# A change to a kernel

A Trainium2 kernel in raw Bass. Each change is traced through the code before it is run; then its result is given, and at the end why.

## The inputs

The reference program's inputs, by name, type and shape:

~~~text
x: float32 [16, 128, 256]
ctx_1024: float32 [16, 128, 256]
g_xattn: float32 [1]
g_ffn: float32 [1]
L0_xattn_ln_g: float32 [256]
L0_xattn_ln_b: float32 [256]
L0_xattn_cln_g: float32 [256]
L0_xattn_cln_b: float32 [256]
L0_xattn_Wq: float32 [256, 1024]
L0_xattn_Wkv: float32 [256, 128]
L0_xattn_Wo: float32 [1024, 256]
L0_xattn_Wff1: float32 [256, 2048]
L0_xattn_Wff2: float32 [1024, 256]
L0_ffn_gate_w: float32 [8, 256]
L0_ffn_up_w: float32 [8, 256, 256]
L0_ffn_up_b: float32 [8, 256]
L0_ffn_down_w: float32 [8, 256, 256]
L0_ffn_down_b: float32 [8, 256]
L0_ffn_sh_up_w: float32 [256, 256]
L0_ffn_sh_up_b: float32 [256]
L0_ffn_sh_down_w: float32 [256, 256]
L0_ffn_sh_down_b: float32 [256]
~~~

## The kernel

This version passes the check below. Parts that the changes do not touch are left out, as marked.

~~~python
from contextlib import ExitStack
import numpy as np
import concourse.bass as bass
from concourse import mybir
F32 = mybir.dt.float32
F32R = mybir.dt.float32r
I32 = mybir.dt.int32
ALU = mybir.AluOpType
ACT = mybir.ActivationFunctionType
AX = mybir.AxisListType
P = 128
NB, D = 16, 256
H, DH = 16, 64
FF = 1024
NE, HID = 8, 256
KT = D // P
NG = NB // 2
GT = 2 * P
NU = 8
NFF = FF // P
EPS = 1e-5
NEWTON = 3
LN_STEPS = 9 + 3 * NEWTON
# ... lines 24 to 44 left out
CHUNKS_A = ["wkv", "wq0", "wq1", "ff1_0", "ff2_0", "wo_0", "ff1_1", "ff1_2", "ff2_1", "wo_1", "ff1_3"]
# ... lines 46 to 49 left out
NCA = len(CHUNKS_A)
NPOS = NE + 1
# ... lines 52 to 54 left out
NTS = NB - 2
NCH = 2 * NTS
TILES = NCH + NE - 1
WINDOW = 4
NWIN = (TILES + 1) // WINDOW
SHIFT = 3
assert (TILES - 3) % WINDOW == 0
# ... lines 62 to 74 stand in the diff
    with stack:
        def sb(name, shape, dt=F32):
            return stack.enter_context(nc.sbuf_tensor(name, shape, dt))
        def sem(name):
            return stack.enter_context(nc.semaphore(name))
# ... lines 80 to 89 left out
        stage = sb("stage", [P, 2, 1024])
        ident = sb("ident", [P, P])
# ... lines 92 to 96 left out
        gates = sb("gates", [P, 2])
        xs = sb("xs", [P, NB, D])
        ct = sb("ct", [P, 2, D])
# ... lines 100 to 106 stand in the diff
        q_t = sb("q_t", [P, 2, H // 2, GT], F32R)
        q = [q_t[:, 0], q_t[:, 1]]
        kz = [sb("kz_h", [P, 2, 2, P], F32R), sb("kz_l", [P, 2, 2, P], F32R)]
# ... lines 110 to 128 left out
        g1 = sb("g1", [P, NB])
        g2 = sb("g2", [P, NB])
        g3 = sb("g3", [P, NB])
        lg, ga = [t.rearrange("p (t e) -> p t e", t=NB) for t in (th[:, 0:P], th[:, P:2 * P])]
        gb, oh1 = [t.rearrange("p (t e) -> p t e", t=NB) for t in (u1[:, 0:P], u1[:, P:2 * P])]
        comb = uf[:, 0:NPOS * NB].rearrange("p (c t) -> p c t", c=NPOS)
        shared = weights[:, 0:2048].rearrange("p (m k n) -> p m k n", m=4, k=KT)
        experts = weights[:, 4096:]
        lo_hot = weights[:, 2048:2048 + WAVE * P].rearrange("p (n c) -> p n c", n=WAVE)
# ... lines 138 to 144 stand in the diff
        token = consts[:, 168:168 + NTS]
        slot_token = consts[:, 192:192 + TILES].bitcast(I32)
        token_slot = consts[:, 240:240 + NCH].bitcast(I32)
        window = consts[0:1, 272:272 + NWIN].bitcast(I32)
        rank = spare[:, 0:NTS * NE].rearrange("p (t e) -> p t e", e=NE)
        slots8 = spare[:, 128:128 + NCH * NE].rearrange("p (t e) -> p t e", e=NE)
# ... lines 151 to 162 stand in the diff
        norm_rows = nc.dram_tensor("norm_rows", (NTS * P, D), F32).ap()
        slot_rows = nc.dram_tensor("slot_rows", (TILES * P, D), F32).ap()
        bias_rows = nc.dram_tensor("bias_rows", (2, 2 * NE + 1, D), F32).ap()
        bank = [stack.enter_context(nc.psum_tensor(f"bank{i}", [P, 512], F32)) for i in range(8)]
        sc_ps, t_ps, pv_ps, out_ps, mix_ps = bank[0:2], bank[2], bank[3], bank[4], bank[5:8]
        up_ps, dn_ps = bank[0:4], bank[4:8]
# ... lines 169 to 171 left out
        x_in = [sem(f"x_in{g}") for g in range(NG)]
# ... lines 173 to 176 left out
        chunk_split_done = [sem(f"chunk_split_done{n}") for n in range(NCA)]
        ring_hi_done = sem("ring_hi_done")
# ... lines 179 to 191 left out
        x1norm_done = sem("x1norm_done")
# ... lines 193 to 209 left out
        wo_done = sem("wo_done")
# ... lines 211 to 218 left out
        shifted_done = sem("shifted_done")
        gexp_done = sem("gexp_done")
        bias_done = sem("bias_done")
# ... lines 222 to 227 stand in the diff
        sort_consts = sem("sort_consts")
        chosen_done = sem("chosen_done")
# ... lines 230 to 235 stand in the diff
        xg_ready = sem("xg_ready")
        tile_up_filled = sem("tile_up_filled")
# ... lines 238 to 243 left out
        y_stored = [sem(f"y_stored{i}") for i in range(4)]
# ... lines 245 to 247 left out
        silu_done = sem("silu_done")
        hh_done = sem("hh_done")
        h_ready = sem("h_ready")
        dn_filled = sem("dn_filled")
        dn_freed = sem("dn_freed")
        written = sem("written")
        block = stack.enter_context(nc.Block())
        def buffer(n):
            if n < NCA:
                i = n % NSTAGE
                return (stage[:, i, :] if i < 2 else spare[:, (i - 2) * 1024:(i - 1) * 1024]), i
            i = (n - NCA) % 4
            return (stage[:, i, :] if i < 2 else pr.rearrange("p s h n -> p (s h n)") if i == 2
                    else spare[:, 1024:2048]), i
# ... lines 262 to 275 left out
        def chunk_split(n):
            c, (src, _) = CHUNKS_A[n], buffer(n)
            i = int(c[-1])
            if c.startswith("wq"):
                return src, wq[0][:, i, :], wq[1][:, i, :]
            if c.startswith("ff1"):
                w = [t.rearrange("p k (h n) -> p (k h) n", h=2)[:, :, 256 * i:256 * i + 256] for t in wf1]
# ... lines 283 to 288 stand in the diff
                c = n - NCA
                s = s.rearrange("p (m k n) -> p m k n", m=2, k=KT)
                pair = (sh_up_w, sh_down_w) if c == 0 else (up_w[c - 1], down_w[c - 1])
                return [(s[:, m], w.rearrange("(k p) n -> p k n", p=P)) for m, w in enumerate(pair)]
# ... lines 293 to 298 left out
            if name.startswith("ff1"):
                src = Wff1.rearrange("(k p) (h n) -> p k h n", p=P, h=2)[:, :, :, 256 * i:256 * i + 256]
                dst = s.rearrange("p (k h n) -> p k h n", k=KT, h=2)
# ... lines 302 to 306 left out
        def landed(eng, n):
            eng.wait_ge(stage_full[buffer(n)[1]], stage_value(n))
        def split(eng, n):
            eng.wait_ge(chunk_split_done[n] if n < NCA else ring_ready, 1 if n < NCA else n - NCA + 1)
# ... lines 311 to 313 left out
        def _(sp):
# ... lines 315 to 317 left out
            def load_ctx(g):
                if g > 0:
                    sp.wait_ge(cnorm_done, g)
                sp.dma_start(ct[:, :, :], ctx_in[2 * g:2 * g + 2].rearrange("b p d -> p b d")
                             ).then_inc(ctx_loaded, 16)
            def load_chunk(n):
                buf = buffer(n)[1]
                before = [m for m in range(n) if buffer(m)[1] == buf]
                if before:
                    split(sp, before[-1])
                for dst, src in chunk_loads(n):
                    sp.dma_start(dst, src).then_inc(stage_full[buf], 16)
# ... lines 330 to 337 left out
            sp.wait_ge(bias_split, 2)
            for a in range(2):
                for at, r in ((0, slice(5, 5 + NE)), (NE, slice(33, 33 + NE)), (2 * NE, slice(32, 33))):
                    sp.dma_start(bias_rows[a, at:at + r.stop - r.start],
                                 xmT[a][r, 0, (NB - 2) * P:NB * P].bitcast(F32)).then_inc(bias_stored, 16)
            load_ctx(2)
            load_chunk(NCA)
            load_chunk(NCA + 1)
            for g in range(NG - 1):
                sp.wait_ge(x1norm_done, g + 1)
                sp.dma_start(norm_rows[g * GT:(g + 1) * GT].rearrange("(b p) d -> p b d", p=P), xn[:, 0:2, :]
# ... lines 349 to 363 stand in the diff
                sp.dma_start(slot_rows[t * P:(t + 1) * P], ys[:, t % 4, :]).then_inc(y_stored[t % 4], 16)
            for s in range(STEPS):
                sp.wait_ge(back_added, 2 * min(TPS * (s + 1), NTS))
                if s == STEPS - 1:
                    sp.wait_ge(dn_freed, USE_DENSE + NE)
                sp.dma_start(out[TPS * s:TPS * (s + 1)].rearrange("b p d -> p b d"), xs[:, TPS * s:TPS * (s + 1), :]
                             ).then_inc(written, 16)
            sp.wait_ge(written, 16 * STEPS)
        @block.gpsimd
        def _(pool):
            pool.memset(ident[:, :], 0.0).then_inc(ident_done, 1)
# ... lines 375 to 378 left out
            pool.dma_start(dbrow[1:NPOS, :], down_b).then_inc(dbrow_in, 16)
# ... lines 380 to 382 left out
            def split_lo(n):
                src, hi, lo = chunk_split(n)
                pool.wait_ge(chunk_hi_done, n)
                pool.tensor_tensor(lo, src, hi.bitcast(F32), ALU.subtract).then_inc(chunk_split_done[n], 1)
            def transposed_lo(dst, count, ready):
                pool.wait_ge(tfh_done, count)
                pool.tensor_tensor(dst[1][:, :, :], tf[:, :, :], dst[0][:, :, :].bitcast(F32), ALU.subtract
                                   ).then_inc(ready, 1)
            def iteration(g, first=False, last=False):
                for s in range(NU):
                    u = g * NU + s
                    pool.wait_ge(rden_done, u + 1)
                    pool.tensor_tensor(pr[:, s % 2], pr[:, s % 2],
                                       rden[:, s % 2, :].unsqueeze(2).broadcast_to((P, 4, P)),
                                       ALU.mult).then_inc(probs_ready, 1)
# ... lines 398 to 413 left out
            iteration(NG - 1, last=True)
            pool.wait_ge(xnT_ready, NG)
            pool.iota(iota_lo, [[1, P]], base=0, channel_multiplier=0, allow_small_or_imprecise_dtypes=True)
            pool.iota(iota_tile, [[1, 40]], base=0, channel_multiplier=0, allow_small_or_imprecise_dtypes=True)
# ... lines 418 to 434 stand in the diff
            pool.wait_ge(ff2_done, NG * NU)
            pool.wait_ge(wo_done, NG * NU)
            pool.memset(ones.bitcast(F32), 1.0)
            pool.memset(brow.bitcast(F32), 0.0).then_inc(brow_zeroed, 1)
            pool.memset(before.bitcast(F32), 1.0).then_inc(sort_consts, 1)
            pool.wait_ge(sort_consts, 2)
            pool.affine_select(out=before, in_=before.bitcast(F32), compare_op=ALU.is_gt, fill=0.0,
                               base=0, pattern=[[1, P]], channel_multiplier=-1).then_inc(sort_consts, 1)
# ... lines 443 to 449 stand in the diff
                pool.indirect_dma_start(rows_g[:, t % 4, :], None, norm_rows[:, :],
                                        bass.IndirectOffsetOnAxis(ap=slot_token[:, t:t + 1], axis=0)
                                        ).then_inc(gathered[t % 4], 16)
            pool.wait_ge(gT_filled, TILES)
            for i in range(4):
                pool.wait_ge(y_stored[i], 16 * len(range(i, TILES, 4)))
# ... lines 456 to 463 left out
        def _(act):
# ... lines 465 to 473 left out
            def transposed_hi(name, g, first, last, dst):
                act.wait_ge(mix_freed, mix_index(name, g, first, last) + 1)
                act.activation(dst[:, :, :], tf[:, :, :], ACT.Copy).then_inc(tfh_done, 1)
            def keys_values_hi(g, first, last):
# ... lines 478 to 486 left out
                act.activation(vv[0][:, :, :], halves(b, 2)[:, :, 0:P], ACT.Copy).then_inc(vh_done, 1)
            def queries_hi(pair, g, first, last):
                b = mix_ps[mix_bank(f"QP{pair}", g, first, last)]
                act.wait_ge(mix_filled, mix_index(f"QP{pair}", g, first, last) + 1)
                act.activation(q[0][:, 2 * pair:2 * pair + 2, :], halves(b, 2), ACT.Copy).then_inc(qh_done, 1)
            def attended_hi(u, very_first):
                act.wait_ge(pv_filled, u + 1)
                if not very_first:
                    act.wait_ge(wo_done, u)
# ... lines 496 to 500 left out
            def probs_hi(u, very_first):
# ... lines 502 to 504 left out
                act.activation(pT[0][:, :], t_ps[:, :], ACT.Copy).then_inc(pTh_done, 1)
            def iteration(g, first=False, last=False):
                for s in range(NU + 2):
# ... lines 508 to 510 left out
                    if 1 <= s <= NU:
# ... lines 512 to 514 left out
                        act.activation(uT[0][:, (s - 1) % 2, :], uf[:, :], ACT.Copy).then_inc(uh_done, 1)
# ... lines 516 to 532 left out
                    if s < NU:
# ... lines 534 to 537 left out
                        act.activation(th[:, :], b[:, GT:2 * GT], ACT.Tanh, scale=0.5).then_inc(tanh_done, 1)
# ... lines 539 to 546 left out
            def split_hi(n):
                src, hi, _ = chunk_split(n)
                landed(act, n)
                act.activation(hi, src, ACT.Copy).then_inc(chunk_hi_done, 1)
# ... lines 551 to 562 left out
            def up_bias(pos):
                act.activation(bias[:, :, :], cols[:, :, bass.ds(pos + 4, 1)], ACT.Copy).then_inc(bias_done, 1)
            def hidden_hi(step, parity, pos, n):
                act.wait_ge(bias_done, pos + 1)
                for m in range(KT):
# ... lines 568 to 570 left out
                    act.activation(hf[:, m, 0:n], up_ps[2 * parity + m][:, 0:n], ACT.Silu,
                                   bias=bias[:, m, :]).then_inc(silu_done, 1)
                    act.wait_ge(silu_done, step * KT + (m + 1))
                    if m == 0:
                        if isinstance(step, int):
                            if step >= 2:
                                act.wait_ge(dn_filled, USE_DOWN[step - 2] + 2 if step < 6 else USE_DENSE + step - 5)
                        else:
                            act.wait_ge(dn_filled, step + (USE_DENSE - 5))
                    act.activation(hh[:, parity, 0, m, 0:n], hf[:, m, 0:n], ACT.Copy).then_inc(hh_done, 1)
            act.wait_ge(cols_done, 1)
            up_bias(0)
# ... lines 583 to 591 stand in the diff
                    if not (isinstance(t, int) and t < 1):
                        act.wait_ge(tile_up_filled, t)
                    act.activation(xg[0][:, (c + 1) % 2], halves(bank[(c + 1) % 2], 4)[:, 0:2, :], ACT.Copy
                                   ).then_inc(xgh_done, 1)
                if runs(t):
                    act.wait_ge(tile_up_filled, t + 1)
# ... lines 598 to 603 stand in the diff
                        act.wait_ge(tile_down_filled, t - 2)
# ... lines 605 to 616 stand in the diff
            with act.Fori(0, NE // 2 - 1) as i:
                for j in range(2):
                    up_bias(i * 2 + (3 + j))
                    hidden_hi(i * 2 + (STEPS + 2 + j), j, i * 2 + (3 + j), GT)
        @block.vector
        def _(dve):
            def norm_step(call, k, lo, hi, g_ctx, g_x, g_x1, after):
                c = slice(lo, hi)
                if k == 0:
                    if after:
                        dve.wait_ge(*after)
                else:
                    dve.wait_ge(ln_step, ln_base(call) + k)
                if k < 3:
                    tiles = [None if g_ctx is None else [ct[:, i, :] for i in range(2)],
                             None if g_x is None else x_tiles(g_x), None if g_x1 is None else x_tiles(g_x1)][k]
                    if tiles:
                        for i, t in enumerate(tiles):
                            done = dve.bn_stats(bn[:, 2 * k + i, :], t)
                    else:
                        done = dve.memset(rt[:, c], 0.0)
                elif k == 3:
                    dve.tensor_tensor(mean[:, c], bn[:, c, 1], bn[:, c, 4], ALU.add)
                    dve.tensor_tensor(rt[:, c], bn[:, c, 1], bn[:, c, 4], ALU.subtract)
                    done = dve.tensor_tensor(var[:, c], bn[:, c, 2], bn[:, c, 5], ALU.add)
                elif k == 4:
                    done = dve.tensor_tensor(rt[:, c], rt[:, c], rt[:, c], ALU.mult)
                elif k == 5:
                    done = dve.scalar_tensor_tensor(var[:, c], rt[:, c], D / 4.0, var[:, c], ALU.mult, ALU.add)
                elif k == 6:
                    dve.tensor_scalar(mean[:, c], mean[:, c], 0.5, None, ALU.mult)
                    for at, a, b in ((slice(0, 2), 1.0, EPS), (slice(2, 4), 1.0 + EPS, EPS * EPS), (slice(4, 6), 1.0, EPS)):
                        if lo <= at.start < hi:
                            done = dve.tensor_scalar(var[:, at], var[:, at], a / D, b, ALU.mult, ALU.add)
                elif k == 7:
                    done = dve.tensor_scalar(rt[:, c].bitcast(I32), var[:, c].bitcast(I32), 1, None,
                                             ALU.logical_shift_right)
                elif k == 8:
                    done = dve.tensor_scalar(ry[:, c].bitcast(I32), rt[:, c].bitcast(I32), -1.0, float(RSQRT_GUESS),
                                             ALU.mult, ALU.add)
                elif k % 3 == 0:
                    done = dve.tensor_tensor(rt[:, c], ry[:, c], ry[:, c], ALU.mult)
                elif k % 3 == 1:
                    done = dve.scalar_tensor_tensor(rt[:, c], rt[:, c], -0.5, var[:, c], ALU.mult, ALU.mult)
                else:
                    done = dve.scalar_tensor_tensor(ry[:, c], rt[:, c], 1.5, ry[:, c], ALU.add, ALU.mult)
                done.then_inc(ln_step, 1)
            def norm_apply(call, tiles, dst, col, done):
                dve.wait_ge(ln_step, ln_base(call) + LN_STEPS)
                for i, t in enumerate(tiles):
                    last = dve.tensor_scalar(dst[:, i, :], t, mean[:, col + i:col + i + 1], ry[:, col + i:col + i + 1],
                                             ALU.subtract, ALU.mult)
                last.then_inc(done, 1)
            def x_tiles(g):
                return [xs[:, bass.ds(g * 2 + i, 1), :].rearrange("p a n -> p (a n)") for i in range(2)]
# ... lines 672 to 703 left out
            def early_lo(n):
                src, hi, lo = chunk_split(n)
# ... lines 706 to 764 left out
            def iteration(g, first=False, last=False):
# ... lines 766 to 843 left out
                dve.wait_ge(wo_done, g * NU + NU)
# ... lines 845 to 855 left out
            def link(ins):
                nonlocal links
                links += 1
                ins.then_inc(link_done, 1)
                dve.wait_ge(link_done, links)
# ... lines 861 to 865 left out
            def add_tiles(use, bank_of, t0, pos):
                dve.wait_ge(dn_filled, use + 1)
                dve.wait_ge(dn_freed, use)
                for i in range(2):
                    t = t0 + i
                    done = dve.scalar_tensor_tensor(
                        xs[:, t, :], dn_ps[bank_of % 4][:, i * D:(i + 1) * D],
                        comb[:, bass.ds(pos, 1), t:t + 1].rearrange("p a n -> p (a n)"), xs[:, t, :],
                        ALU.mult, ALU.add)
                done.then_inc(dn_freed, 1)
            def add_shared(j):
# ... lines 877 to 889 stand in the diff
            def per_tile(v, t0, t1):
                return v[:, t0:t1].unsqueeze(2).broadcast_to((P, t1 - t0, NE))
            def gate_first(t0, t1, count):
                T = slice(t0, t1)
                dve.wait_ge(gexp_done, count)
                link(dve.tensor_reduce(g2[:, T], ga[:, T, :], AX.X, ALU.add))
                link(dve.reciprocal(g3[:, T], g2[:, T]))
                link(dve.tensor_tensor(ga[:, T, :], ga[:, T, :], per_tile(g3, t0, t1), ALU.mult))
                link(dve.tensor_reduce(g1[:, T], ga[:, T, :], AX.X, ALU.max))
                link(dve.tensor_tensor(gb[:, T, :], ga[:, T, :], per_tile(g1, t0, t1), ALU.is_equal))
                link(dve.tensor_tensor(gb[:, T, :], gb[:, T, :], rio[:, T, :], ALU.mult))
                link(dve.tensor_reduce(g3[:, T], gb[:, T, :], AX.X, ALU.max))
                link(dve.tensor_tensor(oh1[:, T, :], rio[:, T, :], per_tile(g3, t0, t1), ALU.is_equal))
            def gate_second(t0, t1):
                T = slice(t0, t1)
                link(dve.scalar_tensor_tensor(lg[:, T, :], oh1[:, T, :], -2.0, ga[:, T, :], ALU.mult, ALU.add))
                link(dve.tensor_reduce(g2[:, T], lg[:, T, :], AX.X, ALU.max))
                link(dve.tensor_tensor(gb[:, T, :], lg[:, T, :], per_tile(g2, t0, t1), ALU.is_equal))
                link(dve.tensor_tensor(gb[:, T, :], gb[:, T, :], rio[:, T, :], ALU.mult))
                link(dve.tensor_reduce(g3[:, T], gb[:, T, :], AX.X, ALU.max))
                link(dve.tensor_tensor(lg[:, T, :], rio[:, T, :], per_tile(g3, t0, t1), ALU.is_equal))
            def gate_weights(t0, t1):
                T = slice(t0, t1)
                link(dve.scalar_tensor_tensor(g3[:, T], g1[:, T], 1e-20, g2[:, T], ALU.add, ALU.add))
                link(dve.reciprocal(g3[:, T], g3[:, T]))
# ... lines 915 to 921 stand in the diff
            dve.memset(chosen[:, NTS * NE:].bitcast(F32), 0.0)
            dve.tensor_tensor(chosen[:, 0:NTS * NE].rearrange("p (t e) -> p t e", e=NE), oh1[:, 0:NTS, :],
                              lg[:, 0:NTS, :], ALU.add).then_inc(chosen_done, 1)
            hidden_lo(1, 1, ST)
# ... lines 926 to 932 stand in the diff
            a8, b8, c8 = small[:, 0:NE], small[:, NE:2 * NE], small[:, 2 * NE:3 * NE]
            link(dve.tensor_scalar(a8.bitcast(I32), pos[:, NTS, :], P - 1.0, None, ALU.add))
# ... lines 935 to 943 left out
            dve.scalar_tensor_tensor(rank[:, :, :], other.unsqueeze(1).broadcast_to((P, NTS, NE)), float(P),
                                     pos[:, 0:NTS, :], ALU.mult, ALU.add).then_inc(dn_freed, 1)
            dve.wait_ge(dn_freed, USE_RANK + 1)
            dve.tensor_tensor(slots8[:, 0:NTS, :], rank[:, :, :], oh1[:, 0:NTS, :], ALU.mult)
            link(dve.tensor_tensor(slots8[:, NTS:NCH, :], rank[:, :, :], lg[:, 0:NTS, :], ALU.mult))
            fslot, ilo, ihi, flo, fhi = [small[:, 32 + 32 * i:32 + 32 * i + NCH] for i in range(5)]
            link(dve.tensor_reduce(fslot, slots8, AX.X, ALU.add))
            link(dve.tensor_copy(token_slot, fslot))
            dve.tensor_scalar(ilo.bitcast(I32), token_slot, P - 1, None, ALU.bitwise_and)
            link(dve.tensor_scalar(ihi.bitcast(I32), token_slot, 7, None, ALU.logical_shift_right))
# ... lines 954 to 971 stand in the diff
            link(dve.tensor_scalar(tile_expert, tile_expert, NE - 1.0, None, ALU.min))
            by_window = tile_expert.rearrange("p (w k) -> p w k", k=WINDOW)
            link(dve.tensor_copy(pack, by_window[:, 0:NWIN, 0]))
            for k in range(1, WINDOW + 2):
# ... lines 976 to 989 stand in the diff
                    dve.tensor_tensor(xg[1][:, (c + 1) % 2], halves(bank[(c + 1) % 2], 4)[:, 0:2, :],
                                      xg[0][:, (c + 1) % 2].bitcast(F32), ALU.subtract).then_inc(xg_ready, 1)
# ... lines 992 to 995 left out
                if runs(t - 2):
                    dve.wait_ge(tile_down_filled, t - 1)
                    b = (c + 2) % 4
                    if isinstance(t, int):
                        if t >= 6:
                            dve.wait_ge(y_stored[b], 16 * ((t - 2) // 4))
                    else:
# ... lines 1003 to 1022 stand in the diff
                    if i is None:
                        dve.wait_ge(back_in[t % 3], 32 * (t // 3 + 1))
                        at, src, w = xs[:, t, :], back(n + c), (g1, g2)[c][:, t:t + 1]
                        dve.wait_ge(back_added, n + c) if n + c else None
                    else:
                        dve.wait_ge(back_in[t], i * 32 + 32)
                        at = xs[:, bass.ds(i * 3 + t, 1), :].rearrange("p a n -> p (a n)")
                        src = xmT_t[:, bass.ds(i, 1), (n + c) * D:(n + c + 1) * D].rearrange("p a n -> p (a n)").bitcast(F32)
# ... lines 1031 to 1033 left out
                    dve.scalar_tensor_tensor(at, src, w, at, ALU.mult, ALU.add).then_inc(back_added, 1)
# ... lines 1035 to 1046 left out
        def _(pe):
# ... lines 1048 to 1062 left out
            def norm_T(name, g, first, last, gn):
# ... lines 1064 to 1066 left out
                transposes(b, xn[:, 0:2] if isx else xn[:, 2:4]).then_inc(mix_filled, 1)
# ... lines 1068 to 1090 left out
            def logits(b, g):
                for k in range(KT):
                    done = matmul3(b[:, 0:GT], [w[:, k, :] for w in gw],
                                   [t[:, k, bass.ds(g * GT, GT)] for t in xmT], k == 0, k == KT - 1)
                return done
# ... lines 1096 to 1108 left out
            def iteration(g, first=False, last=False):
# ... lines 1110 to 1112 left out
                for s in range(NU + 2):
# ... lines 1114 to 1135 left out
                    if s == 5 and not first:
                        b = mix("X1T", g, first, last)
                        pe.wait_ge(x1norm_done, g)
                        transposes(b, xn[:, 0:2]).then_inc(mix_filled, 1)
                    if s == 6 and not last:
                        norm_T("TXc", g, first, last, g + 1)
                    if s == 7 and not first:
# ... lines 1143 to 1145 left out
                        logits(b, g - 1).then_inc(mix_filled, 1)
# ... lines 1147 to 1202 left out
            with pe.Fori(1, NG - 1) as g:
                iteration(g)
            iteration(NG - 1, last=True)
# ... lines 1206 to 1217 stand in the diff
                        pe.wait_ge(silu_done, step * KT + (m - 2 * KT + 1))
                    for k in range(KT):
                        done = matmul3(up_ps[2 * parity + m][:, 0:n], [w(a, k, m * P, P) for a in range(2)],
                                       [t[:, k, tokens:tokens + n] for t in xmT], k == 0, k == KT - 1)
                    done.then_inc(up_filled, 1)
            def down(step, parity, w, bias_row, b, pair):
                for i in range(2):
                    t = 2 * pair + i
                    add_bias(b[:, i * D:(i + 1) * D], bias_row)
                    for k in range(KT):
                        done = matmul3(b[:, i * D:(i + 1) * D], [hh[:, parity, a, k, t * P:(t + 1) * P] for a in range(2)],
                                       [w(2 + a, k, 0, D) for a in range(2)], False, k == KT - 1)
                done.then_inc(dn_filled, 1)
            def shared_w(m, k, at, n):
# ... lines 1232 to 1237 left out
            def shared_up(j):
                up(j, j % 2, shared_w, j * ST, ST)
# ... lines 1240 to 1246 stand in the diff
                pe.wait_ge(h_ready, e * KT + (STEPS * KT + KT))
                down(e + STEPS, parity, expert_w(e), e * D + NE * D, down_bank(e + USE_DENSE, parity), 0)
            pe.wait_ge(exp_done, NG * NU)
            pe.wait_ge(pT_ready, NG * NU)
            pe.wait_ge(o_ready, NG * NU)
            pe.wait_ge(mix_freed, len(MIX_PRO) + len(MIX_FIRST) + (NG - 2) * len(MIX_MID) + len(MIX_LAST))
            pe.wait_ge(x1_done, NG)
            b = down_bank(USE_LT)
            for t in range(NTS):
                done = pe.transpose(b[:, t * NE:(t + 1) * NE], lgT[:, t * P:(t + 1) * P], ident[0:NE, 0:NE])
            done.then_inc(dn_filled, 1)
# ... lines 1258 to 1264 stand in the diff
            pe.wait_ge(sort_consts, 3)
            pe.wait_ge(chosen_done, 1)
            pe.matmul(b[:, 0:n], before, chosen, start=True, stop=False, skip_group_check=True)
            for d in range(1, NTS + 1):
                done = pe.matmul(b[:, d * NE:n], ones, chosen[:, 0:n - d * NE], start=False, stop=d == NTS,
                                 skip_group_check=True)
# ... lines 1271 to 1298 stand in the diff
                    if loop:
                        pe.wait_ge(gathered[g], loop[0] * 16 + 16 * ((3 + loop[1]) // 4 + 1))
                    else:
                        pe.wait_ge(gathered[g], 16 * ((t + 1) // 4 + 1))
                    b = bank[(c + 1) % 2]
# ... lines 1304 to 1309 stand in the diff
                    pe.wait_ge(xg_ready, t + 1)
                    add_bias(b, e * D)
# ... lines 1312 to 1315 left out
                if runs(t - 1):
                    pe.wait_ge(tile_silu_done, t)
                    b = bank[4 + (c + 1) % 2]
# ... lines 1319 to 1324 stand in the diff
                    pe.wait_ge(hT_ready, t - 1)
                    if not (isinstance(t, int) and t < 4):
                        pe.wait_ge(y_copied, t - 3)
                    add_bias(b, e * D + NE * D)
                    for kt in range(KT):
                        done = matmul3(b, [x[c % 2][:, kt, :] for x in hsT],
# ... lines 1331 to 1345 stand in the diff
            for e in range(2, NE):
                dense_up(e, e % 2)
# ... lines 1348 to 1366 left out
~~~

## The check

Each version is built for the chip and then run in the instruction-level simulator with its race detector on. The run must end, and the outputs must be finite and agree with the reference within bounds. A version can fail by a data race, a semaphore race, a deadlock, NaN or inf, wrong values, a read of memory that it has not written, or a refusal by the build. The simulator fills memory that was never written with NaN and refuses most reads of bytes that still belong to an earlier tile.

## Change 1, to the kernel above

~~~diff
--- before.py
+++ after.py
@@ -62,13 +62,10 @@
 TCOLS = TILES + TILES % 2
 WAVE = NTS
 USE_LT = 0
-USE_DOWN = [1, 4, 6, 12]
+USE_DOWN = [1, 4, 6, 9]
 USE_RANK = 3
 USE_X1T = 8
-USE_IDS = 9
-USE_GL = 10
-USE_LT2 = 11
-USE_DENSE = 14
+USE_DENSE = 11
 def program(nc, x, ctx_in, g_xattn, g_ffn, ln_g, ln_b, cln_g, cln_b, Wq, Wkv, Wo, Wff1, Wff2,
             gate_w, up_w, up_b, down_w, down_b, sh_up_w, sh_up_b, sh_down_w, sh_down_b, out):
     stack = ExitStack()
@@ -100,7 +97,7 @@
         xn = sb("xn", [P, 4, D])
         tf = sb("tf", [P, KT, GT])
         acts = sb("acts", [P, 9 * 512], F32R)
-        xnT, cnT, uT = [[acts[:, 512 * i:512 * (i + 1)].rearrange("p (k n) -> p k n", k=2) for i in (n, n + 1)]
+        cnT, xnT, uT = [[acts[:, 512 * i:512 * (i + 1)].rearrange("p (k n) -> p k n", k=2) for i in (n, n + 1)]
                         for n in (0, 2, 4)]
         pT = [acts[:, 512 * i:512 * (i + 1)] for i in (6, 7)]
         oT = [acts[:, 4096 + D * i:4096 + D * (i + 1)].rearrange("p (k n) -> p k n", k=2) for i in (0, 1)]
@@ -138,7 +135,7 @@
         chosen = weights[:, 4096 - (NTS + 1) * NE:4096]
         hi_hot = [t.rearrange("p a b n -> p (a b n)")[:, 0:WAVE * TCOLS].rearrange("p (n c) -> p n c", n=WAVE)
                   for t in kz]
-        brow = acts[:, 0:(2 * NE + 1) * D]
+        shared_brow, brow = acts[:, 0:D], acts[:, D:D + 2 * NE * D]
         ones, before = vv[0][:, 0, :], vv[0][:, 1, :]
         consts = tf.rearrange("p k n -> p (k n)")
         iota_lo, iota_tile = consts[:, 0:P], consts[:, P:P + 40]
@@ -151,12 +148,13 @@
         small = spare[:, 384:576]
         tile_cmp = spare[0:1, 576:576 + 40 * NE].rearrange("p (t e) -> p t e", e=NE)
         tile_expert = spare[0:1, 900:940]
+        is_tile = ct.rearrange("p a n -> p (a n)")[:, 0:WAVE * TCOLS]
         pack = spare[0:1, 940:940 + NWIN]
         rows_g = spare[:, 0:4 * D].rearrange("p (s n) -> p s n", s=4)
         xg = kz
         hs = ct
         hsT = [wkk, wv]
-        ys = xn
+        ys = stage[:, 0, :].rearrange("p (s n) -> p s n", s=4)
         last_lgT = all_rows[0:NE, :]
         hh = q_t.rearrange("p a m n -> p (a m n)").rearrange("p (s a m n) -> p s a m n", s=2, a=2, m=KT)
         hf = xn.rearrange("p a n -> p (a n)").rearrange("p (m n) -> p m n", m=KT)
@@ -222,6 +220,8 @@
         comb_done = sem("comb_done")
         bias_split = sem("bias_split")
         bias_stored = sem("bias_stored")
+        shared_zeroed = sem("shared_zeroed")
+        shared_brow_in = sem("shared_brow_in")
         brow_zeroed = sem("brow_zeroed")
         brow_in = sem("brow_in")
         rows_stored = sem("rows_stored")
@@ -230,6 +230,8 @@
         hot_done = sem("hot_done")
         wave_used = sem("wave_used")
         sorted_done = sem("sorted_done")
+        last_logits_filled = sem("last_logits_filled")
+        last_logits_copied = sem("last_logits_copied")
         gathered = [sem(f"gathered{i}") for i in range(4)]
         gT_filled = sem("gT_filled")
         xgh_done = sem("xgh_done")
@@ -283,6 +285,9 @@
                 return src.rearrange("p (k n) -> p k n", k=4), w[0], w[1]
             w = [t[:, 4 * i:4 * i + 4, :] for t in (wf2 if c.startswith("ff2") else wo)]
             return src.rearrange("p (k n) -> p k n", k=4), w[0], w[1]
+        def expert_split(c):
+            dst = shared if c == 0 else experts[:, (c - 1) * 2048:c * 2048].rearrange("p (m k n) -> p m k n", m=4, k=KT)
+            return buffer(NCA + c)[0].rearrange("p (m k n) -> p m k n", m=2, k=KT), dst
         def chunk_loads(n):
             s, _ = buffer(n)
             if n >= NCA:
@@ -349,15 +354,21 @@
                              ).then_inc(rows_stored, 16)
                 if g + 3 < NG:
                     load_ctx(g + 3)
+            sp.wait_ge(bias_stored, 16 * 6)
+            sp.wait_ge(shared_zeroed, 1)
+            for a in range(2):
+                sp.dma_start(shared_brow[32 * a:32 * a + 1, :].bitcast(F32), bias_rows[a, 2 * NE:2 * NE + 1]
+                             ).then_inc(shared_brow_in, 16)
             sp.wait_ge(pT_filled, NG * NU)
             load_chunk(NCA + 2)
-            sp.wait_ge(bias_stored, 16 * 6)
+            sp.wait_ge(dn_filled, USE_LT + 1)
+            load_chunk(NCA + 3)
+            load_chunk(NCA + 4)
             sp.wait_ge(brow_zeroed, 1)
             for a in range(2):
                 sp.dma_start(brow[32 * a:32 * a + 1, :].bitcast(F32),
-                             bias_rows[a].rearrange("(o r) d -> o (r d)", o=1)).then_inc(brow_in, 16)
-            sp.wait_ge(dn_filled, USE_LT + 1)
-            for c in range(3, NPOS):
+                             bias_rows[a, 0:2 * NE].rearrange("(o r) d -> o (r d)", o=1)).then_inc(brow_in, 16)
+            for c in range(5, NPOS):
                 load_chunk(NCA + c)
             for t in range(TILES):
                 sp.wait_ge(y_copied, t + 1)
@@ -418,17 +429,18 @@
             pool.iota(token, [[P, NTS]], base=0, channel_multiplier=1, allow_small_or_imprecise_dtypes=True
                       ).then_inc(sort_consts, 1)
             def split_expert(c):
-                src = buffer(NCA + c)[0].rearrange("p (m k n) -> p m k n", m=2, k=KT)
-                dst = shared if c == 0 else experts[:, (c - 1) * 2048:c * 2048].rearrange(
-                    "p (m k n) -> p m k n", m=4, k=KT)
+                src, dst = expert_split(c)
                 landed(pool, NCA + c)
-                for m in range(2):
-                    pool.tensor_scalar(dst[:, 2 * m], src[:, m], 1.0, None, ALU.mult).then_inc(ring_hi_done, 1)
-                pool.wait_ge(ring_hi_done, 2 * c + 2)
+                if c < 2:
+                    for m in range(2):
+                        done = pool.tensor_scalar(dst[:, 2 * m], src[:, m], 1.0, None, ALU.mult)
+                    done.then_inc(ring_hi_done, 1)
+                pool.wait_ge(ring_hi_done, c + 1)
                 for m in range(2):
                     done = pool.tensor_tensor(dst[:, 2 * m + 1], src[:, m], dst[:, 2 * m].bitcast(F32), ALU.subtract)
                 done.then_inc(ring_ready, 1)
             pool.wait_ge(mix_filled, mix_index("QP3", NG - 1, False, True) + 1)
+            pool.memset(shared_brow.bitcast(F32), 0.0).then_inc(shared_zeroed, 1)
             split_expert(0)
             pool.wait_ge(mix_filled, mix_index("FF7", NG - 1, False, True) + 1)
             split_expert(1)
@@ -443,7 +455,7 @@
             for c in range(2, NPOS):
                 split_expert(c)
             pool.wait_ge(rows_stored, 16 * (NG - 1))
-            pool.wait_ge(dn_freed, USE_IDS + 1)
+            pool.wait_ge(sorted_done, 1)
             for t in range(TILES):
                 if t >= 4:
                     pool.wait_ge(gT_filled, t - 3)
@@ -583,9 +595,21 @@
             act.wait_ge(shifted_done, 1)
             act.activation(ga[:, 0:NTS, :], gb[:, 0:NTS, :], ACT.Exp).then_inc(gexp_done, 1)
             act.wait_ge(rows_stored, 16 * (NG - 1))
+            def expert_hi(c):
+                src, dst = expert_split(c)
+                landed(act, NCA + c)
+                act.activation(dst[:, 0::2], src, ACT.Copy).then_inc(ring_hi_done, 1)
             hidden_hi(0, 0, 0, ST)
+            act.wait_ge(wo_done, NG * NU)
+            act.wait_ge(ring_hi_done, 2)
+            expert_hi(2)
+            expert_hi(3)
             hidden_hi(1, 1, 0, ST)
+            for c in (4, 5, 6):
+                expert_hi(c)
             hidden_hi(2, 0, 0, ST)
+            for c in (7, 8):
+                expert_hi(c)
             def tile_step(t, c, loop):
                 if runs(t + 1):
                     act.wait_ge(gT_filled, t + 2)
@@ -598,6 +622,9 @@
                     if not (isinstance(t, int) and t < 2):
                         act.wait_ge(hT_filled, t - 1)
                     act.activation(hs[:, c % 2, :], bank[2 + c % 2][:, 0:HID], ACT.Silu).then_inc(tile_silu_done, 1)
+                if loop is None and t == 3:
+                    act.wait_ge(shifted_done, 2)
+                    act.activation(ga[:, NTS:NB, :], gb[:, NTS:NB, :], ACT.Exp).then_inc(gexp_done, 1)
                 if runs(t - 1):
                     act.wait_ge(hT_filled, t)
                     if not (isinstance(t, int) and t < 3):
@@ -605,12 +632,8 @@
                     act.activation(hsT[0][(c + 1) % 2][:, :, :], halves(bank[4 + (c + 1) % 2], 4)[:, 0:2, :], ACT.Copy
                                    ).then_inc(hTh_done, 1)
             tile_loop(act, tile_step)
-            for i in range(4):
-                act.wait_ge(y_stored[i], 16 * len(range(i, TILES, 4)))
             hidden_hi(3, 1, 0, ST)
             up_bias(1)
-            act.wait_ge(shifted_done, 2)
-            act.activation(ga[:, NTS:NB, :], gb[:, NTS:NB, :], ACT.Exp).then_inc(gexp_done, 1)
             hidden_hi(STEPS, 0, 1, GT)
             up_bias(2)
             hidden_hi(STEPS + 1, 1, 2, GT)
@@ -877,13 +900,12 @@
                 for half in range(2):
                     add_tiles(USE_DOWN[j] + half, USE_DOWN[j] + half, TPS * j + 2 * half, 0)
             def add_dense(e, parity):
-                add_tiles(e + USE_DENSE, 2 + parity, NTS, e + 1)
-            def gate_logits(t0, t1, use, count):
+                add_tiles(e + USE_DENSE, USE_DENSE + parity, NTS, e + 1)
+            def gate_logits(t0, t1, b, count, filled, copied):
                 T, n = slice(t0, t1), t1 - t0
-                dve.wait_ge(dn_filled, use + 1)
-                dve.tensor_copy(lg[:, T, :], dn_ps[use % 4][:, 0:n * NE].rearrange("p (t e) -> p t e", t=n)
-                                ).then_inc(dn_freed, 1)
-                dve.wait_ge(dn_freed, use + 1)
+                dve.wait_ge(*filled)
+                dve.tensor_copy(lg[:, T, :], b[:, 0:n * NE].rearrange("p (t e) -> p t e", t=n)).then_inc(copied[0], 1)
+                dve.wait_ge(*copied)
                 link(dve.tensor_reduce(g1[:, T], lg[:, T, :], AX.X, ALU.max))
                 dve.tensor_tensor(gb[:, T, :], lg[:, T, :], per_tile(g1, t0, t1), ALU.subtract).then_inc(shifted_done, 1)
                 dve.wait_ge(shifted_done, count)
@@ -915,7 +937,7 @@
                 link(dve.tensor_scalar(g3[:, T], g3[:, T], gates[:, 1:2], None, ALU.mult))
                 dve.tensor_tensor(g1[:, T], g1[:, T], g3[:, T], ALU.mult)
                 link(dve.tensor_tensor(g2[:, T], g2[:, T], g3[:, T], ALU.mult))
-            gate_logits(0, NTS, USE_LT, 1)
+            gate_logits(0, NTS, dn_ps[USE_LT], 1, (dn_filled, USE_LT + 1), (dn_freed, USE_LT + 1))
             gate_first(0, NTS, 1)
             hidden_lo(0, 0, ST)
             gate_second(0, NTS)
@@ -926,7 +948,10 @@
             link(dve.memset(comb[:, 0, :], 1.0))
             link(dve.tensor_scalar(comb[:, 0, :], comb[:, 0, :], gates[:, 1:2], None, ALU.mult))
             add_shared(0)
-            gate_weights(0, NTS)
+            def last_norm(steps):
+                for k in steps:
+                    norm_step(NG + 1, k, 4, 6, None, None, NG - 1, (x1norm_done, NG - 1))
+            last_norm(range(0, 6))
             dve.wait_ge(dn_filled, USE_RANK + 1)
             dve.wait_ge(sort_consts, 3)
             pos = dn_ps[USE_RANK % 4][:, 0:(NTS + 1) * NE].rearrange("p (t e) -> p t e", e=NE)
@@ -954,18 +979,19 @@
             dve.tensor_copy(flo, ilo.bitcast(I32))
             link(dve.tensor_copy(fhi, ihi.bitcast(I32)))
             def hots(w):
-                dve.tensor_tensor(hi_hot[w], fhi[:, w * WAVE:(w + 1) * WAVE].unsqueeze(2).broadcast_to((P, WAVE, TCOLS)),
-                                  iota_tile[:, 0:TCOLS].unsqueeze(1).broadcast_to((P, WAVE, TCOLS)), ALU.is_equal)
-                for n in range(WAVE):
-                    done = dve.tensor_scalar(lo_hot[:, n, :], iota_lo, flo[:, w * WAVE + n:w * WAVE + n + 1],
-                                             token[:, n:n + 1], ALU.is_equal, ALU.mult)
-                done.then_inc(hot_done, 1)
+                eq = is_tile.rearrange("p (n c) -> p n c", n=WAVE)
+                link(dve.tensor_tensor(eq, fhi[:, w * WAVE:(w + 1) * WAVE].unsqueeze(2).broadcast_to((P, WAVE, TCOLS)),
+                                       iota_tile[:, 0:TCOLS].unsqueeze(1).broadcast_to((P, WAVE, TCOLS)), ALU.is_equal))
+                dve.tensor_tensor(hi_hot[w], eq, token.unsqueeze(2).broadcast_to((P, WAVE, TCOLS)), ALU.mult)
+                dve.tensor_tensor(lo_hot, flo[:, w * WAVE:(w + 1) * WAVE].unsqueeze(2).broadcast_to((P, WAVE, P)),
+                                  iota_lo.unsqueeze(1).broadcast_to((P, WAVE, P)), ALU.is_equal).then_inc(hot_done, 1)
             hots(0)
             hidden_lo(2, 0, ST)
             add_shared(1)
-            for k in range(LN_STEPS):
-                norm_step(NG + 1, k, 4, 6, None, None, NG - 1, (x1norm_done, NG - 1))
-            norm_apply(NG + 1, x_tiles(NG - 1), ct[:, :, :], 4, x1norm_done)
+            dve.wait_ge(wave_used, 1)
+            hots(1)
+            add_shared(2)
+            gate_weights(0, NTS)
             link(dve.tensor_tensor(tile_cmp, iota_tile[0:1, :].unsqueeze(2).broadcast_to((1, 40, NE)),
                                    ends[0:1, :].unsqueeze(1).broadcast_to((1, 40, NE)), ALU.is_ge))
             link(dve.tensor_reduce(tile_expert, tile_cmp, AX.X, ALU.add))
@@ -976,14 +1002,29 @@
                 link(dve.scalar_tensor_tensor(pack, by_window[:, k // WINDOW:k // WINDOW + NWIN, k % WINDOW],
                                               float(1 << (SHIFT * k)), pack, ALU.mult, ALU.add))
             link(dve.tensor_copy(window, pack))
-            dve.wait_ge(wave_used, 1)
-            hots(1)
-            add_shared(2)
+            dve.wait_ge(wave_used, 2)
+            dve.tensor_copy(slot_token, bank[3][:, 0:TILES]).then_inc(sorted_done, 1)
+            last_norm(range(6, LN_STEPS))
+            norm_apply(NG + 1, x_tiles(NG - 1), ct[:, :, :], 4, x1norm_done)
             dve.wait_ge(dn_filled, USE_X1T + 1)
             dve.wait_ge(bias_stored, 16 * 6)
             x1_split(NG - 1, dn_ps[USE_X1T % 4]).then_inc(dn_freed, 1)
-            dve.wait_ge(dn_filled, USE_IDS + 1)
-            dve.tensor_copy(slot_token, dn_ps[USE_IDS % 4][:, 0:TILES]).then_inc(dn_freed, 1)
+            def last_gate(t):
+                if t == 1:
+                    dve.wait_ge(last_logits_filled, 1)
+                    dve.tensor_copy(last_lgT, bank[6][0:NE, D:2 * D]).then_inc(last_logits_copied, 1)
+                if t == 2:
+                    gate_logits(NTS, NB, bank[7][:, D:], 2, (last_logits_filled, 2), (last_logits_copied, 2))
+                if t == 3:
+                    gate_first(NTS, NB, 2)
+                if t == 4:
+                    gate_second(NTS, NB)
+                if t == 5:
+                    gate_weights(NTS, NB)
+                    dve.tensor_tensor(oh1[:, NTS:NB, :], oh1[:, NTS:NB, :], per_tile(g1, NTS, NB), ALU.mult)
+                    link(dve.tensor_tensor(lg[:, NTS:NB, :], lg[:, NTS:NB, :], per_tile(g2, NTS, NB), ALU.mult))
+                    link(dve.tensor_tensor(comb[:, 1:NPOS, NTS:NB].rearrange("p e t -> p t e"), oh1[:, NTS:NB, :],
+                                           lg[:, NTS:NB, :], ALU.add))
             def tile_step(t, c, loop):
                 if runs(t + 1):
                     dve.wait_ge(xgh_done, t + 2)
@@ -1003,20 +1044,12 @@
                         i, j = loop
                         dve.wait_ge(y_stored[b], i * 16)
                     dve.tensor_copy(ys[:, b, :], bank[6 + c % 2][:, 0:D]).then_inc(y_copied, 1)
+                if loop is None:
+                    last_gate(t)
             tile_loop(dve, tile_step)
-            dve.wait_ge(dn_filled, USE_GL + 1)
-            dve.tensor_copy(last_lgT, dn_ps[USE_GL % 4][0:NE, 0:GT]).then_inc(dn_freed, 1)
             hidden_lo(3, 1, ST)
-            gate_logits(NTS, NB, USE_LT2, 2)
-            gate_first(NTS, NB, 2)
             hidden_lo(STEPS, 0, GT)
             add_shared(3)
-            gate_second(NTS, NB)
-            gate_weights(NTS, NB)
-            dve.tensor_tensor(oh1[:, NTS:NB, :], oh1[:, NTS:NB, :], per_tile(g1, NTS, NB), ALU.mult)
-            link(dve.tensor_tensor(lg[:, NTS:NB, :], lg[:, NTS:NB, :], per_tile(g2, NTS, NB), ALU.mult))
-            link(dve.tensor_tensor(comb[:, 1:NPOS, NTS:NB].rearrange("p e t -> p t e"), oh1[:, NTS:NB, :],
-                                   lg[:, NTS:NB, :], ALU.add))
             def add_back(t, i=None):
                 n = 2 * t
                 for c in range(2):
@@ -1206,12 +1239,13 @@
             def down_bank(use, parity=None):
                 if parity is not None:
                     pe.wait_ge(dn_freed, use - 1)
-                    return dn_ps[2 + parity]
+                    return dn_ps[(USE_DENSE + parity) % 4]
                 if use >= 4:
                     pe.wait_ge(dn_freed, use - 3)
                 return dn_ps[use % 4]
             def add_bias(b, row):
-                pe.matmul(b, ones, brow[:, bass.ds(row, D)], start=True, stop=False, skip_group_check=True)
+                pe.matmul(b, ones, shared_brow if row is None else brow[:, bass.ds(row, D)], start=True, stop=False,
+                          skip_group_check=True)
             def up(step, parity, w, tokens, n):
                 for m in range(KT):
                     if not (isinstance(step, int) and step < 2):
@@ -1240,7 +1274,7 @@
             def shared_down(j):
                 pe.wait_ge(h_ready, KT * j + KT)
                 for pair in range(2):
-                    down(j, j % 2, shared_w, 2 * NE * D, down_bank(USE_DOWN[j] + pair), pair)
+                    down(j, j % 2, shared_w, None, down_bank(USE_DOWN[j] + pair), pair)
             def dense_up(e, parity):
                 up(e + STEPS, parity, expert_w(e), NTS * P, GT)
             def dense_down(e, parity):
@@ -1258,7 +1292,8 @@
             split(pe, NCA)
             shared_up(0)
             shared_up(1)
-            pe.wait_ge(brow_in, 32)
+            pe.wait_ge(shared_brow_in, 32)
+            pe.wait_ge(sort_consts, 3)
             shared_down(0)
             b = down_bank(USE_RANK)
             n = (NTS + 1) * NE
@@ -1271,28 +1306,28 @@
             done.then_inc(dn_filled, 1)
             shared_up(2)
             shared_down(1)
-            shared_down(2)
             def slot_tokens(b, w):
                 pe.wait_ge(hot_done, w + 1)
                 for n in range(WAVE):
                     done = pe.matmul(b[:, 0:TCOLS], lo_hot[:, n, :], hi_hot[w][:, n, :], start=w + n == 0,
                                      stop=w == 1 and n == WAVE - 1, skip_group_check=True)
                 return done
+            ids = bank[3]
+            pe.wait_ge(silu_done, 2 * KT)
+            slot_tokens(ids, 0).then_inc(wave_used, 1)
+            shared_down(2)
+            slot_tokens(ids, 1).then_inc(wave_used, 1)
             b = down_bank(USE_X1T)
-            ids = down_bank(USE_IDS)
-            slot_tokens(ids, 0).then_inc(wave_used, 1)
             pe.wait_ge(x1norm_done, NG)
             transposes(b, ct[:, :, :]).then_inc(dn_filled, 1)
-            slot_tokens(ids, 1).then_inc(dn_filled, 1)
             for n in range(NE):
                 split(pe, NCA + 1 + n)
-            pe.wait_ge(dn_freed, USE_IDS + 1)
+            pe.wait_ge(brow_in, 32)
+            pe.wait_ge(sorted_done, 1)
+            pe.wait_ge(dn_freed, USE_X1T + 1)
             experts_of = None
             def tile_step(t, c, loop):
                 nonlocal experts_of
-                if (isinstance(t, int) and t in (-1, TILES - 1)) or (loop and loop[1] == 0):
-                    w = loop[0] if loop else 0 if t < 0 else NWIN - 1
-                    experts_of = pe.value_load(window[0:1, bass.ds(w, 1)], min_val=0, max_val=(1 << (6 * SHIFT)) - 1)
                 k = loop[1] if loop else t - 2 if t < WINDOW + 2 else t - 2 - (NWIN - 1) * WINDOW
                 if runs(t + 1):
                     g = (c + 1) % 4
@@ -1304,6 +1339,9 @@
                     for kt in range(KT):
                         done = pe.transpose(b[:, kt * P:(kt + 1) * P], rows_g[:, g, kt * P:(kt + 1) * P], ident[:, :])
                     done.then_inc(gT_filled, 1)
+                if (isinstance(t, int) and t in (-1, TILES - 1)) or (loop and loop[1] == 0):
+                    w = loop[0] if loop else 0 if t < 0 else NWIN - 1
+                    experts_of = pe.value_load(window[0:1, bass.ds(w, 1)], min_val=0, max_val=(1 << (6 * SHIFT)) - 1)
                 if runs(t):
                     e = (experts_of >> (SHIFT * (k + 2))) & (NE - 1)
                     b = bank[2 + c % 2][:, 0:HID]
@@ -1319,6 +1357,14 @@
                     for kt in range(KT):
                         done = pe.transpose(b[:, kt * P:(kt + 1) * P], hs[:, (c + 1) % 2, kt * P:(kt + 1) * P], ident[:, :])
                     done.then_inc(hT_filled, 1)
+                if loop is None and t == 0:
+                    logits(bank[6][:, D:], NG - 1).then_inc(last_logits_filled, 1)
+                if loop is None and t == 1:
+                    pe.wait_ge(last_logits_copied, 1)
+                    for i in range(2):
+                        done = pe.transpose(bank[7][:, D + i * NE:D + (i + 1) * NE], last_lgT[:, i * P:(i + 1) * P],
+                                            ident[0:NE, 0:NE])
+                    done.then_inc(last_logits_filled, 1)
                 if runs(t - 2):
                     e = (experts_of >> (SHIFT * k)) & (NE - 1)
                     b = bank[6 + c % 2][:, 0:D]
@@ -1331,15 +1377,9 @@
                                        [expert_w(e)(2 + a, kt, 0, D) for a in range(2)], False, kt == KT - 1)
                     done.then_inc(tile_down_filled, 1)
             tile_loop(pe, tile_step)
+            shared_up(3)
+            dense_up(0, 0)
             pe.wait_ge(y_copied, TILES)
-            logits(down_bank(USE_GL), NG - 1).then_inc(dn_filled, 1)
-            shared_up(3)
-            b = down_bank(USE_LT2)
-            pe.wait_ge(dn_freed, USE_GL + 1)
-            for t in range(2):
-                done = pe.transpose(b[:, t * NE:(t + 1) * NE], last_lgT[:, t * P:(t + 1) * P], ident[0:NE, 0:NE])
-            done.then_inc(dn_filled, 1)
-            dense_up(0, 0)
             shared_down(3)
             dense_up(1, 1)
             dense_down(0, 0)
~~~

### Trace

1. Hunks in order.
- Constants: `USE_DOWN` ends in 9, `USE_DENSE` is 11, and `USE_IDS/GL/LT2` are gone.
- `cnT` and `xnT` swap places in `acts`. `shared_brow` is `acts[:, 0:256]` and `brow` is 256 to 4352.
- `is_tile` lies on `ct`, and `ys` moves from `xn` to `stage[:, 0, :]`.
- New semaphores: `shared_zeroed`, `shared_brow_in`, `last_logits_filled`, `last_logits_copied`.
- SP: the shared bias row loads early, and chunks 3 and 4 load before `brow`.
- Pool: memset of `shared_brow`; hi halves only for c < 2; gathers wait on `sorted_done`.
- ACT: `expert_hi(2..8)`; the last Exp moves to tile step 3; the `y_stored` waits go.
- DVE: the last norm splits at step 6; token moves into `hi_hot`; ids are read from `bank[3]`; the last gate runs at t = 1 to 5.
- PE: ids go to `bank[3]`, the last logits to banks 6 and 7, and dense banks rotate from `USE_DENSE`.

2. Use numbering. The uses are 0 LT, 1-2 down 0, 3 rank, 4-5, 6-7, 8 X1T, 9-10 down 3, 11 onward dense. DVE increments `dn_freed` as 1, 3, 4, 6, 8, 9, 11, matching each `dve.wait_ge(dn_freed, use)`. Dense 0 writes `dn_ps[11 % 4]` = bank 7 and dense 1 writes `dn_ps[0]` = bank 4. `add_dense` reads `USE_DENSE + parity` modulo 4, the same pair. `hidden_hi` step 5 waits for 9+2 = 11, and step 6 for 12. The counts agree.

3. Does `shared_brow` overwrite a live `cnT`? Pool's memset follows `mix_filled` at QP3 of the last group. The MIX lists are left out. `split_expert(0)` already reuses the shared weight area after this same wait. Keys must also exist for the last group's attention, but the exact K/V position relative to QP3 is not printed. No printed line shows a conflict.

4. Bias contents. `add_bias` sums all partitions through `ones`; rows 0 and 32 hold hi and lo, the rest is zero from the memset. `bias_rows[a, 16:17]` is the shared row, stored at `2 * NE`. The `brow` DMA carries 16*256 = 4096 elements into 4096. PE waits `shared_brow_in` 32 and `sort_consts` 3, and Pool's `ones` memset precedes the third increment. Expert biases wait on `brow_in` 32 before the tile loop.

5. `ring_hi_done`. Pool makes it 1 and 2. ACT waits for 2, then makes 3 to 9. Pool's split of c waits for c+1. Chunk 6 loads after `ring_ready` 3, which needs only hi 3; chunk 8 needs `ring_ready` 5, which needs hi 5, before ACT's (7, 8). There is no cycle. SP's reuse of a buffer waits for `ring_ready`, and Pool's increment there follows ACT's read. ACT writes the old ff2/wo area after `shifted_done` 1, which follows LT on PE. The Trainium skill's TensorE page has matmuls completing in program order, so ff2 and wo are done. `dst[:, 0::2]` picks planes 0 and 2, matching `src` [P, 2, 2, 256].

6. Ids. WAVE*TCOLS = 14*36 = 504, fitting `ct` and `kz` at 512. Each product is still one-hot times token, with token now on the hi side, at most 1791. Both operands remain in the same kind of tile. Bank 3 was last used by `shared_up(1)`; `pe.wait_ge(silu_done, 2 * KT)` closes that read. `shared_up(2)` uses banks 0 and 1. Wave 0 starts and wave 1 accumulates; `shared_down(2)` between them uses banks 6 and 7, so bank 3's bits stay set. `hots(1)` rewrites `lo_hot` after `wave_used` 1. DVE copies after 2, and PE enters the tile loop after `sorted_done` 1.

7. Order between DVE and PE. PE: down 0, rank, up 2, down 1, wave 0, down 2, wave 1, X1T. DVE: add 0, rank, `hots(0)`, lo 2, add 1, `hots(1)`, add 2, ids copy, norm, X1T. Down 2 needs `dn_freed` 4, given by rank, and lo 2. Every wait has an earlier producer.

8. Gathers write `spare[:, 0:1024]` after `sorted_done`. The last readers of rank, small, `tile_cmp` and pack finish at `link(dve.tensor_copy(window, pack))`, before that increment. `is_tile` is read by `hots(1)` before `norm_apply` writes `ct`, and DVE's own `link` waits stand between the two. The norm split holds: step 6 waits for base+6, after exactly six increments.

9. `ys` on stage 0. Chunks 0, 4 and 8 use it. PE waits for `split(pe, NCA + 8)` before any tile down, and DVE writes `ys` only after `tile_down_filled`. `hf` on `xn` therefore no longer meets the y stores, so the removed ACT waits have no bytes to guard.

10. Last gate, bank 6. PE writes logits to columns 256 to 511 at t = 0. DVE copies at t = 1. PE waits `last_logits_copied` 1 before its t = 2 down into bank 6. Does PE's t = 1 wait block DVE? The gT and hs transposes come earlier in that step, so DVE's step 1 can finish.

11. Last gate, bank 7. PE transposes to columns 256 to 271 at t = 1, and DVE copies them at the end of step 2. PE's t = 3 down writes columns 0 to 255 of bank 7. What orders these? `pe.wait_ge(hT_ready, 2)` and `xg_ready` 4 are both met inside DVE's step 2, before the copy, and `y_copied` is waited on only from t = 4. Nothing printed orders them. The bytes are disjoint, and the start flag clears bits, not data, so values stay. The Trainium skill's PSUM page warns that a TensorE write and a VectorE read in one bank and quadrant at once collide.

12. Can they coincide? After tile 0's down, DVE has one 256-column copy and then the 16-column copy. PE has two transposes, a bias and six matmuls of 256 columns, and two more transposes that wait on ACT, before it touches bank 7. The copy comes well ahead in the simulated schedule, though the dependency is missing.

13. ACT's Exp at t = 3 waits `shifted_done` 2 from DVE's step 2, and DVE's `gate_first` at t = 3 follows. No cycle. The `comb` columns for tiles 14 and 15 are done at t = 5, before `add_dense`. The moved `value_load` still precedes both uses of `experts_of`.

14. Tail. `shared_up(3)` takes banks 2 and 3 after `tile_silu_done` TILES; `dense_up(0)` takes 0 and 1 after `xg_ready` TILES. Downs follow `y_copied` TILES. The back-gather waits are left out.

15. Weighing. Byte ordering, counts and values close everywhere in print. The riskiest new access is DVE's read of bank 7 beside PE's t = 3 write. It touches other columns and is separated only by time, so a bank-level ordering check would report B. In the expected schedule it does not coincide, and a pass is the likelier result.

Verdict before the run: it passes the check (chance of passing: 60 in 100).

### Result

The version failed with a data race.

~~~text
PsumBankConflict: PSUM bank conflict (core 0): PE WRITE(bank7) and the earlier DVE READ(bank7) both use PSUM bank 7, partitions 0-31, and nothing orders them: the earlier instruction is DVE instruction #974 and engine PE is only synchronized with DVE instructions through #972.
Prior Instruction I-2648 : DVE TensorCopy wait:S[last_logits_filled]>=2 out=[dt.float32@th_set+112:[[256, 128], [1, 16]]] in=[dt.float32@bank7_set+256:[[512, 128], [1, 16]]]  update:S[last_logits_copied]++1
Current Instruction I-5032 :  PE Matmult out=[dt.float32@bank7_set:[[512, 128], [1, 256]]] in=[dt.float32r@acts_set:R[PE_tmp_5030][[4608, 128], [1, 256]], dt.float32r@vv_h_set:[[256, 128], [1, 128]]] start_tensor_calc=True stop_tensor_calc=False tile_size=(128, 128) tile_position=(0, 0) 
Prior Instruction Traceback:
  File 
~~~

## Trying a fix

Step 11 of the trace found this. The earlier DVE READ, I-2648 (#974), copies `bank7_set+256`, 16 columns. The current PE WRITE, I-5032, is the bias matmul of the t = 3 down, and PE knows DVE only through #972. PE must wait for `last_logits_copied` at 2.

~~~diff
--- before.py
+++ after.py
@@ -1367,4 +1367,6 @@
                     done.then_inc(last_logits_filled, 1)
                 if runs(t - 2):
+                    if loop is None and t == 3:
+                        pe.wait_ge(last_logits_copied, 2)
                     e = (experts_of >> (SHIFT * k)) & (NE - 1)
                     b = bank[6 + c % 2][:, 0:D]
~~~

The second increment of `last_logits_copied` belongs to the reported copy, so PE's first tile write to bank 7 now follows it. DVE makes that copy at the end of step 2, from PE work of steps up to 2, so the new wait closes no cycle. Bank 6 already has its wait for 1. The remaining risk is a second fault in the tail or the late gate, whose surrounding lines are partly left out. Chance of passing: 82 in 100.

The patched version passed the check.

The run confirms that this one wait closes the reported race and that no other fault shows in the check; the patched version was not run on a chip. The patch cures the fault, because the vector engine's copy itself carries the second increment. The last gate stays inside the tile loop. Only the freedom of tile 1's down to start before that copy has ended is given up.

## Why change 1 failed

The checker asks for an order between accesses of two engines to one PSUM bank and quadrant, so disjoint columns do not separate the copy from the next down. Before the change, the last logits used their own `down_bank` uses after the tile loop; each copy incremented `dn_freed`, and the bank's next use waited on it. The change moved them into spare columns, outside that count.

The Trainium skill's PSUM page says that such an overlap raises a collision error and that colliding reads mostly get wrong data. A chip is exposed whenever the two coincide; how often they would was not measured.

The trace in hindsight. Step 11 found the exact pair and wrote "Nothing printed orders them". Step 12 then set it aside with "The copy comes well ahead in the simulated schedule", and step 15 forecast a pass because the two would not coincide. That assumed that the detector needs overlap in time. The check names a race detector, which asks for an order. Step 15 even stated that a bank-level ordering check would report B, then ranked a timing guess above it.

Step 12's list of work gives distance and no order. Step 10's bank 6 closure stands: `pe.wait_ge(last_logits_copied, 1)` at t = 1 precedes the t = 2 write. The patched version gives bank 7 the matching wait for 2 and passes.

To carry over. When a spare part of a PSUM bank is lent to another use, find what orders each of the borrower's accesses against every other engine's access to that bank in the same quadrants, whatever the columns; a time gap between the two is not an order.
